# A change to a kernel

A Trainium2 kernel in raw Bass. Each change is traced through the code before it is run; then its result is given, and at the end why.

## The inputs

From the reference program:

~~~python
kernel_name = 'mk_macaron_d2_jaxref_r8_4f1001'
~~~

The reference program's inputs, by name, type and shape:

~~~text
L0_attn_hidden_states: float32 [4, 1024, 256]
L0_attn_Wq: float32 [2048, 256]
L0_attn_bq: float32 [2048]
L0_attn_Wk: float32 [512, 256]
L0_attn_bk: float32 [512]
L0_attn_Wv: float32 [512, 256]
L0_attn_bv: float32 [512]
L0_attn_Wo: float32 [256, 2048]
L0_ffn_weight: float32 [256, 256]
L0_ffn_bias: float32 [256]
L1_attn_w_qkv: float32 [256, 6144]
L1_attn_w_out: float32 [2048, 256]
L1_ffn_Wr: float32 [256, 1]
L1_ffn_br: float32 [1]
L1_ffn_W1: float32 [256, 1024]
L1_ffn_b1: float32 [1024]
L1_ffn_W2: float32 [1024, 256]
L1_ffn_b2: float32 [256]
~~~

## The kernel

This version passes the check below. Parts that the changes do not touch are left out, as marked.

~~~python
import concourse.bass as bass
from concourse import mybir
from contextlib import ExitStack
F32 = mybir.dt.float32
F32R = mybir.dt.float32r
BF16 = mybir.dt.bfloat16
ALU = mybir.AluOpType
ACT = mybir.ActivationFunctionType
AX = mybir.AxisListType
P = 128
B, S, D = 4, 1024, 256
KT = D // P
TB = S // P
NT = B * TB
H, HD = 16, 128
KVH = 4
GQ = H // KVH
CH = 512
NC = S // CH
TC = CH // P
# ... lines 21 to 28 left out
def split3(nc, out, ah, al, bh, bl, start, stop):
    nc.tensor.matmul(out, al, bh, start=start, stop=False)
    nc.tensor.matmul(out, ah, bh, start=False, stop=False)
    return nc.tensor.matmul(out, ah, bl, start=False, stop=stop)
FIRST, MID, LAST, TAIL, AHEAD = "first", "mid", "last", "tail", "ahead"
class Shared:
    def __init__(self, nc, ctx):
        def sb(name, shape, dt):
            return ctx.enter_context(nc.sbuf_tensor(name, shape, dt))
        self.x = sb("x_resident", [P, NT, D], F32)
        self.ident = sb("ident", [P, P], F32)
# ... lines 40 to 45 left out
        self.stats = sb("ln_stats", [P, LNT, 6], F32)
# ... lines 47 to 49 left out
        self.rstd = sb("ln_rstd", [P, LNT], F32)
        self.nc = nc
        self.sems = []
    def sem(self, name):
        self.sems.append(self.nc.alloc_semaphore(name=name))
        return self.sems[-1]
# ... lines 56 to 61 left out
        def sb(name, shape, dt):
            return ctx.enter_context(nc.sbuf_tensor(name, shape, dt))
# ... lines 64 to 70 left out
        ps_s = ctx.enter_context(nc.psum_tensor("ps_s", [P, D], F32))
        s_x, s_w, s_id, s_v, s_t = (sh.sem(n) for n in ("u_x", "u_w", "u_ident", "u_dve", "u_pe"))
# ... lines 73 to 122 left out
def aggregate(nc, dve, sh, s_mv, g, n=TB):
    mean_e, m2_e, mean_o, m2_o = (sh.stats[:, 0:n, i] for i in (1, 2, 4, 5))
    nc.vector.tensor_tensor(sh.agg[:, 0, 0:n], mean_e, mean_o, ALU.subtract).then_inc(s_mv, 1)
    nc.vector.tensor_tensor(sh.agg[:, 1, 0:n], mean_e, mean_o, ALU.add).then_inc(s_mv, 1)
    nc.vector.tensor_tensor(sh.agg[:, 2, 0:n], m2_e, m2_o, ALU.add)
    dve.wait_ge(s_mv, 5 * g + 2)
    nc.vector.scalar_tensor_tensor(sh.agg[:, 3, 0:n], sh.agg[:, 0, 0:n], 0.25, sh.agg[:, 0, 0:n],
                                   ALU.mult, ALU.mult).then_inc(s_mv, 1)
    nc.vector.tensor_scalar(sh.mean[:, 0:n], sh.agg[:, 1, 0:n], 0.5, None, ALU.mult).then_inc(s_mv, 1)
    dve.wait_ge(s_mv, 5 * g + 3)
    nc.vector.scalar_tensor_tensor(sh.var[:, 0:n], sh.agg[:, 2, 0:n], 1.0 / D, sh.agg[:, 3, 0:n],
                                   ALU.mult, ALU.add).then_inc(s_mv, 1)
def layernorm_tile(nc, sh, out, x_tile, j):
    return nc.vector.tensor_scalar(out, x_tile, sh.mean[:, j:j + 1], sh.rstd[:, j:j + 1], ALU.subtract, ALU.mult)
def x_tile(sh, t):
    return sh.x[:, bass.ds(t, 1), :].rearrange("p a d -> p (a d)")
# ... lines 139 to 141 left out
        def sb(name, shape, dt):
            return ctx.enter_context(nc.sbuf_tensor(f"{tag}_{name}", shape, dt))
        xn = sb("xn", [P, G, D], F32)
        amax = sb("amax", [P, G], F32)
        scale = sb("scale", [P, 2, G], F32)
# ... lines 147 to 151 left out
        ps_t = [ctx.enter_context(nc.psum_tensor(f"{tag}_ps_t{i}", [P, 4, KT, P], BF16)) for i in range(2)]
# ... lines 153 to 276 left out
        self.stats, self.mv, self.eps, self.rstd = (sh.sem(f"{tag}_{n}") for n in ("stats", "mv", "eps", "rstd"))
def ln_statistics(nc, dve, sh, ln, g, tile0, n=TB):
    for j in range(n):
        nc.vector.bn_stats(sh.stats[:, j, :], x_tile(sh, tile0 + j)).then_inc(ln.stats, 1)
    dve.wait_ge(ln.stats, g * n + n)
    aggregate(nc, dve, sh, ln.mv, g, n)
def ln_rstd(nc, pool, sh, ln, g, n=TB):
    pool.wait_ge(ln.mv, 5 * g + 5)
    nc.gpsimd.tensor_tensor(sh.rstd[:, 0:n], sh.var[:, 0:n], sh.eps[:, 0:n], ALU.add).then_inc(ln.eps, 1)
    pool.wait_ge(ln.eps, g + 1)
    nc.gpsimd.tensor_tensor(sh.rstd[:, 0:n], sh.rstd[:, 0:n], sh.mhalf[:, 0:n], ALU.pow).then_inc(ln.rstd, 1)
def linear_attention_phase(nc, sh, kv_w, kv_b, q_w, out_w):
# ... lines 289 to 294 left out
    with ExitStack() as ctx:
        def sb(name, shape, dt):
            return ctx.enter_context(nc.sbuf_tensor(f"li_{name}", shape, dt))
        def pair(name, shape):
            return sb(f"{name}_hi", shape, F32R), sb(f"{name}_lo", shape, F32R)
        def sem(name):
            return sh.sem(f"li_{name}")
        xn = sb("xn", [P, TB, D], F32)
        xh, xl = pair("xnT", [P, KT, S])
        wh, wl = pair("wkv", [P, KT, 2 * KV])
# ... lines 305 to 315 left out
        bias = sb("bias", [P, 2, 2], F32)
        norm = sb("norm", [P, TC], F32)
        rnorm = sb("rnorm", [P, TC], F32)
        zero = sb("zero", [P, KT * HD], F32)
        ps_a = [ctx.enter_context(nc.psum_tensor(f"li_ps_a{i}", [P, 2 * CH], F32)) for i in range(2)]
        ps_y = ctx.enter_context(nc.psum_tensor("li_ps_y", [P, 4, CH], F32))
        ln = Ln(sh, "li")
        s_w, s_wh, s_wl, s_ones, s_xn, s_xT, s_xh, s_xl = (sem(n) for n in (
            "w", "wh", "wl", "ones", "xn", "xT", "xh", "xl"))
        s_kv, s_z, s_u, s_e, s_phik = (sem(n) for n in ("kv", "z", "u", "e", "phik"))
        s_kh, s_kl, s_vh, s_vl = (sem(n) for n in ("kh", "kl", "vh", "vl"))
# ... lines 327 to 331 left out
        s_q, s_uq, s_eq, s_f, s_ph, s_pl, s_y, s_norm, s_rn, s_x = (sem(n) for n in (
            "q", "uq", "eq", "f", "ph", "pl", "y", "norm", "rn", "x"))
# ... lines 334 to 338 left out
        def values(kv, t):
            return kv[:, t, KV:].rearrange("p (a b) -> p a b", a=2)[:, :, 0:2 * HD]
        def steps(eng, b, step, after=None):
# ... lines 342 to 509 left out
            def normalise(b, c):
                dve.wait_ge(ln.rstd, b + 1)
                for j in range(c * TC, (c + 1) * TC):
                    last = layernorm_tile(nc, sh, xn[:, j, :], x_tile(sh, b * TB + j), j)
                last.then_inc(s_xn, 1)
# ... lines 515 to 668 left out
def routed_ffn_phase(nc, sh, tag, a):
    JUNK = 4
    with ExitStack() as ctx:
        def sb(name, shape, dt):
            return ctx.enter_context(nc.sbuf_tensor(f"{tag}_{name}", shape, dt))
        def pair(name, shape):
            return sb(f"{name}_hi", shape, F32R), sb(f"{name}_lo", shape, F32R)
        def sem(name):
            return sh.sem(f"{tag}_{name}")
        xn = sb("xn", [P, NT, D], F32)
        w_raw = sb("w_raw", [P, KT * DFF], F32)
        w1h, w1l = pair("w1", [P, KT, DFF])
        w2h, w2l = pair("w2", [P, FT, D])
        zero = sb("zero", [P, KT * DFF // 4], F32)
# ... lines 683 to 688 left out
        before = sb("before", [P, P], F32)
# ... lines 690 to 694 left out
        nmax = sb("nmax", [P, B], F32)
# ... lines 696 to 703 left out
        half = sb("half", [P, NC, TC, D], F32)
# ... lines 705 to 711 left out
        ps_r = [ctx.enter_context(nc.psum_tensor(f"{tag}_ps_r{i}", [P, S], F32)) for i in range(2)]
        ps_t = [ctx.enter_context(nc.psum_tensor(f"{tag}_ps_t{i}", [P, 4, P], F32)) for i in range(2)]
        ps_f = ctx.enter_context(nc.psum_tensor(f"{tag}_ps_f", [P, KT, TOPK], F32))
        ps_z = ctx.enter_context(nc.psum_tensor(f"{tag}_ps_z", [P, 2, TB], F32))
        ln = Ln(sh, tag)
        s_w1, s_w2, s_small, s_const, s_io, s_wsplit = (sem(n) for n in ("w1", "w2", "small", "const", "io", "wsplit"))
        s_xn, s_dot, s_l, s_r, s_nm, s_cnt, s_cmp, s_rank, s_sel, s_hot = (sem(n) for n in (
            "xn", "dot", "l", "r", "nm", "cnt", "cmp", "rank", "sel", "hot"))
        s_half = sem("half")
        s_part, s_col = sem("part"), sem("col")
        s_e, s_es, s_z, s_zs, s_zi, s_wt = (sem(n) for n in ("e", "es", "z", "zs", "zi", "wt"))
        s_f, s_fh, s_fl, s_t, s_hotT = (sem(n) for n in ("f", "fh", "fl", "t", "hotT"))
        s_h, s_g, s_gh, s_gl, s_o, s_ob, s_oh, s_ol, s_y, s_x = (sem(n) for n in (
# ... lines 725 to 729 left out
        def _(sp):
# ... lines 731 to 738 left out
        def _(pool):
# ... lines 740 to 751 left out
            def add_half(b):
                for c in range(NC):
                    pool.wait_ge(s_half, NC * b + c + 1)
                    at = slice(b * TB + TC * c, b * TB + TC * c + TC)
                    last = nc.gpsimd.tensor_tensor(sh.x[:, at, :], half[:, c], sh.x[:, at, :], ALU.add)
                last.then_inc(s_x, 1)
            def split(raw, high, low, count):
                n = zero.shape[1]
                for i in range(4):
                    nc.gpsimd.tensor_tensor(high[:, i * n:(i + 1) * n], raw[:, i * n:(i + 1) * n], zero[:],
                                            ALU.add).then_inc(s_wsplit, 1)
                pool.wait_ge(s_wsplit, count + 4)
                nc.gpsimd.tensor_tensor(low, raw[:], high.bitcast(F32), ALU.subtract).then_inc(s_wsplit, 1)
# ... lines 765 to 777 left out
        def _(dve):
# ... lines 779 to 798 left out
            def compare(b):
# ... lines 800 to 805 left out
                for j in range(TB):
                    t = b * TB + j
                    own = logit[:, t:t + 1]
# ... lines 809 to 833 left out
            def gathered(b):
                bt = slice(b * TB, (b + 1) * TB)
                at = (slice(None), slice(None), slice(b * TOPK, (b + 1) * TOPK))
# ... lines 837 to 864 left out
            for k in range(FT):
                dve.wait_ge(s_gh, k + 1)
                nc.vector.tensor_tensor(gl[:, k, :], g[:, k % 2, :], gh[:, k, :].bitcast(F32), ALU.subtract).then_inc(s_gl, 1)
            dve.wait_ge(s_wt, B)
            def output(b):
                dve.wait_ge(s_o, b + 1)
                if b >= 2:
                    dve.wait_ge(s_ol, b - 1)
                nc.vector.tensor_tensor(o[:, b % 2, :], ps_t[b % 2][:].rearrange("p a b -> p (a b)")[:, 0:D], b2[:],
                                        ALU.add).then_inc(s_ob, 1)
                dve.wait_ge(s_oh, b + 1)
                nc.vector.tensor_tensor(ol[:, b % 2, :], o[:, b % 2, :], oh[:, b % 2, :].bitcast(F32),
                                        ALU.subtract).then_inc(s_ol, 1)
            def scatter(b):
                for j in range(TB):
# ... lines 880 to 882 left out
                    src = ps_r[j // 4][:, (j % 4) * D:(j % 4 + 1) * D]
                    last = nc.vector.scalar_tensor_tensor(sh.x[:, t, :], src, weight[:, t:t + 1], sh.x[:, t, :],
# ... lines 885 to 894 left out
        def _(act):
            def rows(b):
                bt = slice(b * TB, (b + 1) * TB)
                act.wait_ge(s_nm, b + 1)
                nc.scalar.activation(ex[:, bt], logit[:, bt], ACT.Exp, bias=nmax[:, b:b + 1]).then_inc(s_e, 1)
                act.wait_ge(s_f, b + 1)
                nc.scalar.activation(fh[:, :, b * TOPK:(b + 1) * TOPK], ps_f[:], ACT.Copy).then_inc(s_fh, 1)
                for c in range(2):
                    act.wait_ge(s_t, 2 * b + c + 1)
                    nc.scalar.activation(hotT[:, b * TB + 4 * c:b * TB + 4 * c + 4, :], ps_t[c][:], ACT.Copy).then_inc(s_hotT, 1)
            def halve(b):
                for c in range(NC):
                    act.wait_ge(s_xn, TB * b + TC * c + TC)
                    if b:
                        act.wait_ge(s_x, b)
                    at = slice(b * TB + TC * c, b * TB + TC * c + TC)
                    nc.scalar.activation(half[:, c], xn[:, at, :], ACT.Copy, scale=0.5).then_inc(s_half, 1)
# ... lines 912 to 916 left out
            for k in range(FT):
# ... lines 918 to 920 left out
                nc.scalar.activation(g[:, k % 2, :], ps_r[(k % 4) // 2][:, (k % 2) * CH:(k % 2 + 1) * CH], ACT.Gelu,
                                     bias=b1[:, k:k + 1]).then_inc(s_g, 1)
                act.wait_ge(s_g, k + 1)
                nc.scalar.activation(gh[:, k, :], g[:, k % 2, :], ACT.Copy).then_inc(s_gh, 1)
            for b in range(B):
# ... lines 926 to 928 left out
                nc.scalar.activation(oh[:, b % 2, :], o[:, b % 2, :], ACT.Copy).then_inc(s_oh, 1)
        @block.tensor
        def _(pe):
            pe.wait_ge(s_const, 5 + TB)
            def rows(b):
# ... lines 934 to 976 left out
            for k in range(FT):
                if k >= 4:
                    pe.wait_ge(s_g, k - 3)
                out = ps_r[(k % 4) // 2][:, (k % 2) * CH:(k % 2 + 1) * CH]
                for i in range(KT):
                    last = split3(nc, out, w1h[:, i, k * P:(k + 1) * P], w1l[:, i, k * P:(k + 1) * P], fh[:, i, :], fl[:, i, :],
# ... lines 983 to 986 left out
            def output(b):
                if b >= 2:
                    pe.wait_ge(s_ob, b - 1)
                out = ps_t[b % 2][:].rearrange("p a b -> p (a b)")[:, 0:D]
                rs = slice(b * TOPK, (b + 1) * TOPK)
                for k in range(FT):
                    if b == 0:
                        pe.wait_ge(s_gl, k + 1)
                    last = split3(nc, out, gh[:, k, rs], gl[:, k, rs], w2h[:, k, :], w2l[:, k, :],
                                  start=(k == 0), stop=(k == FT - 1))
                last.then_inc(s_o, 1)
            def scatter(b):
                pe.wait_ge(s_ol, b + 1)
# ... lines 1000 to 1004 left out
                    nc.tensor.matmul(out, hotT[:, t, :], ol[:, b % 2, :], start=True, stop=False)
                    last = nc.tensor.matmul(out, hotT[:, t, :], oh[:, b % 2, :], start=False, stop=True)
                    if j % 2:
                        last.then_inc(s_y, 1)
            output(0)
            for b in range(B):
# ... lines 1011 to 1038 stand in the diff
        def pair(name, shape):
# ... lines 1040 to 1054 stand in the diff
        rsum = sb("row_sum", [P, 2, TB], F32)
        rinv = sb("row_inv", [P, 2, TB], F32)
        ps_s = [ctx.enter_context(nc.psum_tensor(f"at_ps_s{i}", [P, S], F32)) for i in range(2)]
        ps_t = ctx.enter_context(nc.psum_tensor("at_ps_t", [P, 4, P], F32))
        ps_o = ctx.enter_context(nc.psum_tensor("at_ps_o", [P, CH], F32))
# ... lines 1060 to 1229 stand in the diff
                                                negate=True).then_inc(s_max, 1)
# ... lines 1231 to 1372 stand in the diff
        setup_phase(nc, sh, a["x"], a["ffn_w"], a["ffn_b"])
        quant_ffn_phase(nc, sh, "qa")
        linear_attention_phase(nc, sh, a["lin_kv_w"], a["lin_kv_b"], a["lin_q_w"], a["lin_out_w"])
        sh.recycle()
        quant_ffn_phase(nc, sh, "qb")
        routed_ffn_phase(nc, sh, "fa", a)
# ... lines 1379 to 1381 left out
def kernel(**inputs):
    import numpy as np
    import concourse.bacc as bacc
    from concourse.bass_utils import run_bass_kernel_spmd as run
# ... lines 1386 to 1388 left out
    arrays = {
        "x": tr("L0_attn_hidden_states").reshape(B * S, D),
        "ffn_w": tr("L0_ffn_weight"),
        "ffn_b": tr("L0_ffn_bias"),
        "lin_kv_w": kv_w.reshape(2 * KVH * HD, KT, P).transpose(2, 1, 0).reshape(P, KT * 2 * KVH * HD),
        "lin_kv_b": np.concatenate([tr("L0_attn_bk"), tr("L0_attn_bv")]),
        "lin_q_w": np.concatenate([
            tr("L0_attn_Wq").reshape(H, HD, KT, P).transpose(0, 3, 2, 1).reshape(H, P, KT * HD),
            tr("L0_attn_bq").reshape(H, HD, 1)], axis=2),
        "lin_out_w": tr("L0_attn_Wo").reshape(D, KVH, GQ, HD).transpose(1, 3, 2, 0).reshape(KVH, HD, GQ * D),
# ... lines 1399 to 1417 left out
~~~

## The check

Each version is built for the chip and then run in the instruction-level simulator with its race detector on. The run must end, and the outputs must be finite and agree with the reference within bounds. A version can fail by a data race, a semaphore race, a deadlock, NaN or inf, wrong values, a read of memory that it has not written, or a refusal by the build. The simulator fills memory that was never written with NaN and refuses most reads of bytes that still belong to an earlier tile.

## Change 1, to the kernel above

~~~diff
--- before.py
+++ after.py
@@ -1011,28 +1011,45 @@
                 if b < B - 1:
                     output(b + 1)
                 scatter(b)
-JOBS = [(0, "K", 0), (0, "VT", 0), (1, "K", 1), (2, "Y", 0), (3, "Y", 1), (4, "VT", 1),
-        (4, "V", 0), (5, "Q", 0), (5, "V", 1), (6, "Y", 2), (7, "Y", 3), (7, "Q", 1)]
-LATE = {("V", 1)}
-def taken_in(mode, slot, late):
-    return [(bank, kind, part) for bank, at, kind, part in jobs_of(mode)
-            if slot is None or ((kind, part) in LATE) == late and slot == at + late]
-def jobs_of(mode):
-    has_last, has_next = mode in (MID, LAST, TAIL), mode in (FIRST, MID, AHEAD)
-    return [(k % 2, slot, kind, part) for k, (slot, kind, part) in enumerate(JOBS)
-            if (has_last if kind == "Y" else has_next)]
-def bank_before(mode, bank, kind, part):
-    before = {AHEAD: None, FIRST: AHEAD, MID: MID, LAST: MID, TAIL: LAST}[mode]
-    seen = [(b, k, p, 0) for b, _, k, p in jobs_of(mode)]
-    at = seen.index((bank, kind, part, 0))
-    seen = ([(b, k, p, 1) for b, _, k, p in jobs_of(before)] if before else []) + seen[:at]
-    seen = [(k, p, back) for b, k, p, back in seen if b == bank]
-    return seen[-1] if seen else None
-GB = 2
-UNITS = GB * H
+UNITS = B * H
 SC = float(HD) ** -0.5
+RING = 4
+NORM_UNIT, TURN_UNIT = 7, 9
+def attention_jobs():
+    order, place, highs = {}, {}, {}
+    for u in range(-1, UNITS + 1):
+        own, nxt, last = 0 <= u < UNITS, u + 1 < UNITS, u >= 1
+        h = u % H
+        rows = []
+        if nxt:
+            rows += [(0, "K", u + 1, 0, False), (1, "K", u + 1, 1, False)]
+        if last:
+            rows += [(2, "Y", u - 1, 0, False), (3, "Y", u - 1, 1, False)]
+        if own and u // H < B - 1 and TURN_UNIT <= h < TURN_UNIT + 4:
+            rows += [(3, "X", u // H + 1, h - TURN_UNIT, True)]
+        if u % 2 and nxt:
+            rows += [(4, "V", (u + 1) // 2, 0, False)]
+        if u % 2 == 0 and own:
+            rows += [(4, "V", u // 2, 2, False)]
+        if nxt:
+            rows += [(5, "Q", u + 1, 0, False)]
+        if u % 2 and nxt:
+            rows += [(5, "V", (u + 1) // 2, 1, own)]
+        if u % 2 == 0 and own:
+            rows += [(5, "V", u // 2, 3, True)]
+        if last:
+            rows += [(6, "Y", u - 1, 2, False), (7, "Y", u - 1, 3, False)]
+        if nxt:
+            rows += [(7, "Q", u + 1, 1, False)]
+        order[u] = rows
+        for _, kind, v, part, _ in rows:
+            place[kind, v, part] = len(place)
+            if kind != "Y":
+                highs[kind, v, part] = len(highs)
+    return order, place, highs
 def attention_phase(nc, sh, w_in):
     WK, WQ, WV, WO = 0, 1, 2, 3
+    order, place, highs = attention_jobs()
     with ExitStack() as ctx:
         def sb(name, shape, dt):
             return ctx.enter_context(nc.sbuf_tensor(f"at_{name}", shape, dt))
@@ -1040,15 +1057,16 @@
             return sb(f"{name}_hi", shape, F32R), sb(f"{name}_lo", shape, F32R)
         def sem(name):
             return sh.sem(f"at_{name}")
-        xh, xl = pair("xnT", [P, GB, KT, S])
-        wst = sb("w_raw", [P, 4, KT * HD], F32)
-        wh, wl = pair("w", [P, 4, KT * HD])
+        xh, xl = pair("xnT", [P, 2, KT, S])
+        xs = sb("xn", [P, 2, 2 * D], F32)
+        raw = sb("w_raw", [P, RING, KT * HD], F32)
+        wh, wl = pair("w", [P, 3, KT * HD])
+        wvh, wvl = pair("wv", [P, KT, 2 * HD])
         qh, ql = pair("q", [P, S])
         kh, kl = pair("k", [P, 2, S])
-        vT = sb("vT", [P, S], F32)
         zero = sb("zero", [P, D], F32)
-        vh, vl = pair("v", [P, 2, TB, HD])
-        prob = sb("prob", [P, 4, S], F32)
+        vh, vl = pair("v", [P, 2, TB, 2 * HD])
+        prob = sb("prob", [P, 2, S], F32)
         ph, pl = pair("probT", [P, 2, TB, CH])
         oh, ol = pair("oT", [P, CH])
         nmax = sb("neg_max", [P, TB], F32)
@@ -1060,170 +1078,179 @@
         ps_job = [ctx.enter_context(nc.psum_tensor(f"at_ps_job{i}", [P, CH], F32)) for i in range(2)]
         ln = Ln(sh, "at")
         s_zero = sem("zero")
-        s_xn, s_xT, s_xh, s_xl = (sem(n) for n in ("xn", "xT", "xh", "xl"))
-        s_wdma = [sem(f"wdma{i}") for i in range(4)]
-        s_wh, s_wl = ([sem(f"w{n}{i}") for i in range(4)] for n in "hl")
+        s_xn, s_xT, s_xh, s_xl, s_xs = (sem(n) for n in ("xn", "xT", "xh", "xl", "xs"))
+        s_raw = [sem(f"raw{i}") for i in range(RING)]
+        s_wh, s_split = sem("wh"), sem("split")
+        s_w = [sem(f"w{i}") for i in range(4)]
         s_score, s_max, s_exp, s_rinv = (sem(n) for n in ("score", "max", "exp", "rinv"))
         s_pT, s_ph, s_pl = (sem(n) for n in ("pT", "ph", "pl"))
         s_o, s_oh, s_ol = (sem(n) for n in ("o", "oh", "ol"))
-        s_made = {k: sem(f"made_{k}") for k in ("K", "Q", "V", "VT", "Y")}
-        s_high = {k: sem(f"high_{k}") for k in ("K", "Q", "V")}
-        s_taken = {k: sem(f"taken_{k}") for k in ("K", "Q", "V", "VT", "Y")}
-        parts = {"K": 2, "Q": 2, "V": 2, "VT": 2, "Y": 4}
+        s_made, s_high, s_taken = sem("made"), sem("high"), sem("taken")
         block = ctx.enter_context(nc.Block())
-        def unit_of(kind, u):
-            return u - 1 if kind == "Y" else u + 1
-        def sweep(eng, gi, unit):
-            u0 = gi * UNITS
-            unit(FIRST, u0, 0, gi)
-            unit(MID, u0 + 1, 1, gi)
-            for h in range(1, H - 1):
-                for b in range(GB):
-                    unit(MID, u0 + h * GB + b, b, gi)
-            unit(MID, u0 + UNITS - 2, 0, gi)
-            unit(LAST, u0 + UNITS - 1, 1, gi)
-            unit(TAIL, u0 + UNITS, 0, gi)
+        def bank(kind, v, part):
+            return ps_job[place[kind, v, part] % 2]
+        def weight_pieces():
+            yield from ((WK, 0), (WV, 0), (WV, 1), (WQ, 0), (WK, 1), (WQ, 1))
+            for u in range(UNITS):
+                if u + 2 < UNITS:
+                    yield WK, u + 2
+                    if u % 2 == 0:
+                        yield WV, u + 2
+                        yield WV, u + 3
+                yield WO, u
+                if u + 2 < UNITS:
+                    yield WQ, u + 2
         @block.sync
         def _(sp):
-            def load(h, part, n):
-                if n is not None:
-                    sp.wait_ge(s_wl[part], n)
-                sp.dma_start(wst[:, part, :], w_in[bass.ds(h, 1), :, part * D:(part + 1) * D]
-                             .rearrange("a p d -> p (a d)")).then_inc(s_wdma[part], 16)
-            for part in (WK, WV, WQ, WO):
-                load(0, part, None)
-            for h in range(1, H):
-                for part in (WK, WV, WQ, WO):
-                    load(h, part, h)
-            for h in range(0, H):
-                for part in (WK, WV, WQ, WO):
-                    load(h, part, h + H)
+            for n, (part, v) in enumerate(weight_pieces()):
+                if n >= RING:
+                    sp.wait_ge(s_split, n - RING + 1)
+                sp.dma_start(raw[:, n % RING, :], w_in[v % H, :, part * D:(part + 1) * D]).then_inc(s_raw[n % RING], 16)
         @block.gpsimd
         def _(pool):
-            def split(part, n, used, count):
-                pool.wait_ge(s_wdma[part], 16 * n + 16)
-                if count is not None:
-                    pool.wait_ge(used, count)
-                nc.gpsimd.tensor_tensor(wh[:, part, :], wst[:, part, :], zero[:], ALU.add).then_inc(s_wh[part], 1)
-                pool.wait_ge(s_wh[part], n + 1)
-                nc.gpsimd.tensor_tensor(wl[:, part, :], wst[:, part, :], wh[:, part, :].bitcast(F32),
-                                        ALU.subtract).then_inc(s_wl[part], 1)
             nc.gpsimd.memset(zero[:], 0.0).then_inc(s_zero, 1)
             pool.wait_ge(s_zero, 1)
-            for gi in range(0, 2):
-                ln_rstd(nc, pool, sh, ln, gi, GB * TB)
-                n = gi * H
-                split(WK, n, None, None)
-                split(WV, n, None, None)
-                split(WQ, n, None, None)
-                split(WO, n, None, None)
-                for h in range(1, H):
-                    m = gi * H + h
-                    done = GB * m
-                    split(WK, m, s_made["K"], parts["K"] * done)
-                    split(WV, m, s_made["VT"], parts["VT"] * done)
-                    split(WQ, m, s_made["Q"], parts["Q"] * done)
-                    split(WO, m, s_made["Y"], parts["Y"] * done)
+            ln_rstd(nc, pool, sh, ln, 0)
+            zero3 = zero[:].rearrange("p (k d) -> p k d", k=KT)
+            for n, (part, v) in enumerate(weight_pieces()):
+                pool.wait_ge(s_raw[n % RING], 16 * (n // RING) + 16)
+                if part == WV:
+                    hi, lo = (w[:, :, (v % 2) * HD:(v % 2 + 1) * HD] for w in (wvh, wvl))
+                    src, nil = raw[:, n % RING, :].rearrange("p (k d) -> p k d", k=KT), zero3
+                    if v >= 2:
+                        pool.wait_ge(s_made, place["V", v // 2 - 1, 3] + 1)
+                else:
+                    at = min(part, 2)
+                    hi, lo, src, nil = wh[:, at, :], wl[:, at, :], raw[:, n % RING, :], zero[:]
+                    if v >= 1:
+                        kind, last = {WK: ("K", 1), WQ: ("Q", 1), WO: ("Y", 3)}[part]
+                        pool.wait_ge(s_made, place[kind, v - 1, last] + 1)
+                nc.gpsimd.tensor_tensor(hi, src, nil, ALU.add).then_inc(s_wh, 1)
+                pool.wait_ge(s_wh, n + 1)
+                nc.gpsimd.tensor_tensor(lo, src, hi.bitcast(F32), ALU.subtract).then_inc(s_w[part], 1)
+                pool.wait_ge(s_w[part], v + 1)
+                nc.gpsimd.sem_inc(s_split, 1)
+                if part == WK and v - 2 >= 0 and (v - 2) % H == NORM_UNIT and v // H < B - 1:
+                    ln_rstd(nc, pool, sh, ln, v // H + 1)
         @block.scalar
         def _(act):
             def probT_high(u, i, half):
                 act.wait_ge(s_pT, 2 * TB * u + 2 * i + half + 1)
                 nc.scalar.activation(ph[:, i // TC, 4 * half:4 * half + 4, (i % TC) * P:(i % TC + 1) * P],
                                      ps_t[:], ACT.Copy).then_inc(s_ph, 1)
-            def job_high(mode, u, parity, slot, late=False):
-                for bank, kind, part in taken_in(mode, slot, late):
-                    if kind == "Y":
+            def job_high(u, slot, late=False):
+                for at, kind, v, part, behind in order[u]:
+                    if kind == "Y" or behind != late or slot not in (None, at + late):
                         continue
-                    v = unit_of(kind, u)
-                    vpar = 1 - parity
-                    act.wait_ge(s_made[kind], parts[kind] * v + part + 1)
-                    src = ps_job[bank][:]
-                    if kind == "VT":
-                        nc.scalar.activation(vT[:, part * CH:(part + 1) * CH], src, ACT.Copy).then_inc(s_taken[kind], 1)
-                    elif kind == "K":
-                        nc.scalar.activation(kh[:, vpar, part * CH:(part + 1) * CH], src, ACT.Copy).then_inc(s_high[kind], 1)
+                    act.wait_ge(s_made, place[kind, v, part] + 1)
+                    src = bank(kind, v, part)[:]
+                    if kind == "K":
+                        nc.scalar.activation(kh[:, v % 2, part * CH:(part + 1) * CH], src, ACT.Copy).then_inc(s_high, 1)
                     elif kind == "Q":
-                        nc.scalar.activation(qh[:, part * CH:(part + 1) * CH], src, ACT.Copy, scale=SC).then_inc(s_high[kind], 1)
+                        nc.scalar.activation(qh[:, part * CH:(part + 1) * CH], src, ACT.Copy, scale=SC).then_inc(s_high, 1)
+                    elif kind == "V":
+                        nc.scalar.activation(vh[:, v % 2, 2 * part:2 * part + 2, :].rearrange("p a b -> p (a b)"),
+                                             src, ACT.Copy).then_inc(s_high, 1)
                     else:
-                        nc.scalar.activation(vh[:, vpar, TC * part:TC * part + TC, :].rearrange("p a b -> p (a b)"),
-                                             src, ACT.Copy).then_inc(s_high[kind], 1)
+                        nc.scalar.activation(xh[:, v % 2, :, 2 * P * part:2 * P * (part + 1)],
+                                             src.rearrange("p (k t) -> p k t", k=KT), ACT.Copy).then_inc(s_high, 1)
             def out_high(u, half):
                 act.wait_ge(s_o, 2 * u + half + 1)
                 nc.scalar.activation(oh[:], ps_o[:], ACT.Copy).then_inc(s_oh, 1)
-            def unit(mode, u, parity, gi):
-                has_last, has_own = mode != FIRST, mode != TAIL
+            def unit(u):
+                has_last, has_own = u >= 1, u < UNITS
                 for slot in range(TB):
                     back, i = (u - 1, slot + TB - 2) if slot < 2 else (u, slot - 2)
                     turned = has_last if slot < 2 else has_own
                     if turned:
                         probT_high(back, i, 0)
-                    job_high(mode, u, parity, slot, late=True)
+                    job_high(u, slot, late=True)
                     if turned:
                         probT_high(back, i, 1)
                     if has_own:
                         act.wait_ge(s_max, TB * u + slot + 1)
-                        nc.scalar.activation(prob[:, slot % 4, :], ps_s[slot % 2][:], ACT.Exp, bias=nmax[:, slot:slot + 1],
-                                             accum_out=rsum[:, parity, slot:slot + 1]).then_inc(s_exp, 1)
+                        nc.scalar.activation(prob[:, slot % 2, :], ps_s[slot % 2][:], ACT.Exp, bias=nmax[:, slot:slot + 1],
+                                             accum_out=rsum[:, u % 2, slot:slot + 1]).then_inc(s_exp, 1)
                     if slot in (1, 5) and has_last:
                         out_high(u - 1, slot // TC)
-                    job_high(mode, u, parity, slot)
-            for gi in range(0, 2):
-                for c in range(NC * GB):
-                    act.wait_ge(s_xT, NC * GB * gi + c + 1)
-                    nc.scalar.activation(xh[:, c // NC, :, (c % NC) * CH:(c % NC + 1) * CH],
-                                         ps_s[c % 2][:].rearrange("p (k t) -> p k t", k=KT), ACT.Copy).then_inc(s_xh, 1)
-                job_high(AHEAD, gi * UNITS - 1, 1, None)
-                sweep(act, gi, unit)
+                    job_high(u, slot)
+            for c in range(NC):
+                act.wait_ge(s_xT, c + 1)
+                nc.scalar.activation(xh[:, 0, :, c * CH:(c + 1) * CH], ps_s[c][:].rearrange("p (k t) -> p k t", k=KT),
+                                     ACT.Copy).then_inc(s_xh, 1)
+            job_high(-1, None)
+            for u in range(UNITS + 1):
+                unit(u)
         @block.vector
         def _(dve):
             def probT_low(u, i, half):
                 dve.wait_ge(s_ph, 2 * TB * u + 2 * i + half + 1)
                 at = (slice(None), i // TC, slice(4 * half, 4 * half + 4), slice((i % TC) * P, (i % TC + 1) * P))
                 nc.vector.tensor_tensor(pl[at], ps_t[:], ph[at].bitcast(F32), ALU.subtract).then_inc(s_pl, 1)
-            def job_low(mode, u, parity, slot, gi, late=False):
-                for bank, kind, part in taken_in(mode, slot, late):
-                    if kind == "VT":
+            def job_low(u, slot, late=False):
+                for at, kind, v, part, behind in order[u]:
+                    if behind != late or slot not in (None, at + late):
                         continue
-                    v = unit_of(kind, u)
-                    vpar = 1 - parity
-                    src = ps_job[bank][:]
+                    src = bank(kind, v, part)[:]
                     if kind == "Y":
-                        dve.wait_ge(s_made[kind], parts[kind] * v + part + 1)
+                        dve.wait_ge(s_made, place[kind, v, part] + 1)
                         for j in range(2):
                             tile = 2 * part + j
-                            xt = x_tile(sh, gi * GB * TB + vpar * TB + tile)
-                            last = nc.vector.scalar_tensor_tensor(xt, src[:, j * D:(j + 1) * D], rinv[:, vpar, tile:tile + 1],
+                            xt = sh.x[:, v // H * TB + tile, :]
+                            last = nc.vector.scalar_tensor_tensor(xt, src[:, j * D:(j + 1) * D], rinv[:, v % 2, tile:tile + 1],
                                                                   xt, ALU.mult, ALU.add)
-                        last.then_inc(s_taken[kind], 1)
+                        last.then_inc(s_taken, 1)
                         continue
-                    dve.wait_ge(s_high[kind], parts[kind] * v + part + 1)
+                    dve.wait_ge(s_high, highs[kind, v, part] + 1)
                     if kind == "K":
-                        at_ = (slice(None), vpar, slice(part * CH, (part + 1) * CH))
-                        nc.vector.tensor_tensor(kl[at_], src, kh[at_].bitcast(F32), ALU.subtract).then_inc(s_taken[kind], 1)
+                        at_ = (slice(None), v % 2, slice(part * CH, (part + 1) * CH))
+                        nc.vector.tensor_tensor(kl[at_], src, kh[at_].bitcast(F32), ALU.subtract).then_inc(s_taken, 1)
                     elif kind == "Q":
                         at_ = (slice(None), slice(part * CH, (part + 1) * CH))
                         nc.vector.scalar_tensor_tensor(ql[at_], src, SC, qh[at_].bitcast(F32), ALU.mult,
-                                                       ALU.subtract).then_inc(s_taken[kind], 1)
-                    else:
-                        at_ = (slice(None), vpar, slice(TC * part, TC * part + TC))
+                                                       ALU.subtract).then_inc(s_taken, 1)
+                    elif kind == "V":
+                        at_ = (slice(None), v % 2, slice(2 * part, 2 * part + 2))
                         nc.vector.tensor_tensor(vl[at_].rearrange("p a b -> p (a b)"), src,
                                                 vh[at_].rearrange("p a b -> p (a b)").bitcast(F32),
-                                                ALU.subtract).then_inc(s_taken[kind], 1)
+                                                ALU.subtract).then_inc(s_taken, 1)
+                    else:
+                        at_ = (slice(None), v % 2, slice(None), slice(2 * P * part, 2 * P * (part + 1)))
+                        nc.vector.tensor_tensor(xl[at_], src.rearrange("p (k t) -> p k t", k=KT), xh[at_].bitcast(F32),
+                                                ALU.subtract).then_inc(s_taken, 1)
             def out_low(u, half):
                 dve.wait_ge(s_oh, 2 * u + half + 1)
                 nc.vector.tensor_tensor(ol[:], ps_o[:], oh[:].bitcast(F32), ALU.subtract).then_inc(s_ol, 1)
-            def inverse(u, parity, half):
+            def inverse(u, half):
                 dve.wait_ge(s_exp, TB * u + TC * half + TC)
-                at = (slice(None), parity, slice(TC * half, TC * half + TC))
+                at = (slice(None), u % 2, slice(TC * half, TC * half + TC))
                 nc.vector.reciprocal(rinv[at], rsum[at]).then_inc(s_rinv, 1)
-            def unit(mode, u, parity, gi):
-                has_last, has_own = mode != FIRST, mode != TAIL
+            def next_norm(u, slot):
+                b, h = u // H + 1, u % H
+                if b >= B:
+                    return
+                if h == NORM_UNIT:
+                    nc.vector.bn_stats(sh.stats[:, slot, :], sh.x[:, b * TB + slot, :]).then_inc(ln.stats, 1)
+                if h == NORM_UNIT + 1 and slot == 0:
+                    dve.wait_ge(ln.stats, TB * b + TB)
+                    aggregate(nc, dve, sh, ln.mv, b)
+                if TURN_UNIT <= h < TURN_UNIT + 4 and slot < 2:
+                    part = h - TURN_UNIT
+                    tile = 2 * part + slot
+                    if part == 0 and slot == 0:
+                        dve.wait_ge(ln.rstd, b + 1)
+                    if part >= 2 and slot == 0:
+                        dve.wait_ge(s_made, place["X", b, part - 2] + 1)
+                    layernorm_tile(nc, sh, xs[:, part % 2, slot * D:(slot + 1) * D], sh.x[:, b * TB + tile, :],
+                                   tile).then_inc(s_xs, 1)
+            def unit(u):
+                has_last, has_own = u >= 1, u < UNITS
                 for slot in range(TB):
                     back, i = (u - 1, slot + TB - 2) if slot < 2 else (u, slot - 2)
                     turned = has_last if slot < 2 else has_own
                     if turned:
                         probT_low(back, i, 0)
-                    job_low(mode, u, parity, slot, gi, late=True)
+                    job_low(u, slot, late=True)
                     if has_own:
                         dve.wait_ge(s_score, TB * u + slot + 1)
                         nc.vector.tensor_reduce(nmax[:, slot:slot + 1], ps_s[slot % 2][:], AX.X, ALU.max,
@@ -1231,142 +1258,142 @@
                     if turned:
                         probT_low(back, i, 1)
                     if slot == 0 and has_last:
-                        inverse(u - 1, 1 - parity, 1)
+                        inverse(u - 1, 1)
                     if slot == 4 and has_own:
-                        inverse(u, parity, 0)
+                        inverse(u, 0)
                     if slot == 2 and has_last:
                         dve.wait_ge(s_rinv, 2 * u)
                     if slot in (1, 5) and has_last:
                         out_low(u - 1, slot // TC)
-                    job_low(mode, u, parity, slot, gi)
-            for gi in range(0, 2):
-                tile0 = gi * GB * TB
-                ln_statistics(nc, dve, sh, ln, gi, tile0, GB * TB)
-                def normalise(c):
-                    for j in range(TC):
-                        last = layernorm_tile(nc, sh, prob[:, c, j * D:(j + 1) * D], x_tile(sh, tile0 + c * TC + j), c * TC + j)
-                    last.then_inc(s_xn, 1)
-                def input_low(c):
-                    dve.wait_ge(s_xh, NC * GB * gi + c + 1)
-                    at = (slice(None), c // NC, slice(None), slice((c % NC) * CH, (c % NC + 1) * CH))
-                    nc.vector.tensor_tensor(xl[at], ps_s[c % 2][:].rearrange("p (k t) -> p k t", k=KT),
-                                            xh[at].bitcast(F32), ALU.subtract).then_inc(s_xl, 1)
-                dve.wait_ge(ln.rstd, gi + 1)
-                normalise(0)
-                normalise(1)
-                for c in range(2, NC * GB):
-                    input_low(c - 2)
-                    normalise(c)
-                input_low(NC * GB - 2)
-                input_low(NC * GB - 1)
-                job_low(AHEAD, gi * UNITS - 1, 1, None, gi)
-                sweep(dve, gi, unit)
+                    job_low(u, slot)
+                    next_norm(u, slot)
+            ln_statistics(nc, dve, sh, ln, 0, 0)
+            dve.wait_ge(ln.rstd, 1)
+            for c in range(NC):
+                for j in range(TC):
+                    last = layernorm_tile(nc, sh, prob[:, c, j * D:(j + 1) * D], sh.x[:, c * TC + j, :], c * TC + j)
+                last.then_inc(s_xn, 1)
+            for c in range(NC):
+                dve.wait_ge(s_xh, c + 1)
+                at = (slice(None), 0, slice(None), slice(c * CH, (c + 1) * CH))
+                nc.vector.tensor_tensor(xl[at], ps_s[c][:].rearrange("p (k t) -> p k t", k=KT),
+                                        xh[at].bitcast(F32), ALU.subtract).then_inc(s_xl, 1)
+            job_low(-1, None)
+            for u in range(UNITS + 1):
+                unit(u)
         @block.tensor
         def _(pe):
-            def job(mode, u, parity, slot):
-                for bank, at, kind, part in jobs_of(mode):
+            def job(u, slot):
+                for at, kind, v, part, _ in order[u]:
                     if slot not in (None, at):
                         continue
-                    v = unit_of(kind, u)
-                    vpar = 1 - parity
-                    before = bank_before(mode, bank, kind, part)
-                    if before:
-                        k2, p2, back = before
-                        pe.wait_ge(s_taken[k2], parts[k2] * unit_of(k2, u - back) + p2 + 1)
-                    out = ps_job[bank][:]
-                    if kind in ("K", "Q", "VT"):
-                        wpart = {"K": WK, "Q": WQ, "VT": WV}[kind]
-                        if vpar == 0 and part == 0:
-                            pe.wait_ge(s_wl[wpart], v // GB + 1)
+                    n = place[kind, v, part]
+                    if n >= 2:
+                        pe.wait_ge(s_taken, n - 1)
+                    out = bank(kind, v, part)[:]
+                    if kind in ("K", "Q"):
+                        wpart, xpar = {"K": WK, "Q": WQ}[kind], v // H % 2
+                        if part == 0:
+                            pe.wait_ge(s_w[wpart], v + 1)
+                        if kind == "K" and part == 0 and v % H == 0 and v:
+                            pe.wait_ge(s_taken, place["X", v // H, 3] + 1)
                         for k in range(KT):
                             last = split3(nc, out, wh[:, wpart, k * HD:(k + 1) * HD], wl[:, wpart, k * HD:(k + 1) * HD],
-                                          xh[:, vpar, k, part * CH:(part + 1) * CH], xl[:, vpar, k, part * CH:(part + 1) * CH],
+                                          xh[:, xpar, k, part * CH:(part + 1) * CH], xl[:, xpar, k, part * CH:(part + 1) * CH],
                                           start=(k == 0), stop=(k == KT - 1))
                     elif kind == "V":
-                        pe.wait_ge(s_taken["VT"], 2 * v + part + 1)
-                        for j in range(TC):
-                            last = nc.tensor.transpose(out[:, j * P:(j + 1) * P],
-                                                       vT[:, part * CH + j * P:part * CH + (j + 1) * P], sh.ident[:])
+                        xpar = 2 * v // H % 2
+                        if part == 0:
+                            pe.wait_ge(s_w[WV], 2 * v + 2)
+                        for j in range(2):
+                            ts = slice((2 * part + j) * P, (2 * part + j + 1) * P)
+                            for k in range(KT):
+                                last = split3(nc, out[:, j * 2 * HD:(j + 1) * 2 * HD], xh[:, xpar, k, ts], xl[:, xpar, k, ts],
+                                              wvh[:, k, :], wvl[:, k, :], start=(k == 0), stop=(k == KT - 1))
+                    elif kind == "X":
+                        pe.wait_ge(s_xs, TB * (v - 1) + 2 * part + 2)
+                        for j in range(2):
+                            for k in range(KT):
+                                last = nc.tensor.transpose(out[:, k * 2 * P + j * P:k * 2 * P + (j + 1) * P],
+                                                           xs[:, part % 2, j * D + k * P:j * D + (k + 1) * P], sh.ident[:])
                     else:
                         if part % 2 == 0:
                             pe.wait_ge(s_ol, 2 * v + part // 2 + 1)
-                        if vpar == 0 and part == 0:
-                            pe.wait_ge(s_wl[WO], v // GB + 1)
+                        if part == 0:
+                            pe.wait_ge(s_w[WO], v + 1)
                         for j in range(2):
                             at_ = slice((2 * (part % 2) + j) * P, (2 * (part % 2) + j + 1) * P)
                             last = split3(nc, out[:, j * D:(j + 1) * D], oh[:, at_], ol[:, at_],
-                                          wh[:, WO, :], wl[:, WO, :], start=True, stop=True)
-                    last.then_inc(s_made[kind], 1)
-            def scores(u, parity, i):
+                                          wh[:, 2, :], wl[:, 2, :], start=True, stop=True)
+                    last.then_inc(s_made, 1)
+            def scores(u, i):
                 if i % TC == 0:
-                    pe.wait_ge(s_taken["Q"], 2 * u + i // TC + 1)
-                if i == 0:
-                    pe.wait_ge(s_taken["K"], 2 * u + 2)
+                    pe.wait_ge(s_taken, place["Q", u, i // TC] + 1)
                 at = slice(i * P, (i + 1) * P)
                 for c in range(NC):
                     ks = slice(c * CH, (c + 1) * CH)
-                    last = split3(nc, ps_s[i % 2][:, ks], qh[:, at], ql[:, at], kh[:, parity, ks], kl[:, parity, ks],
+                    last = split3(nc, ps_s[i % 2][:, ks], qh[:, at], ql[:, at], kh[:, u % 2, ks], kl[:, u % 2, ks],
                                   start=True, stop=True)
                 last.then_inc(s_score, 1)
             def turn(u, i, half):
                 for j in range(4):
                     kt = 4 * half + j
-                    last = nc.tensor.transpose(ps_t[:, j, :], prob[:, i % 4, kt * P:(kt + 1) * P], sh.ident[:])
+                    last = nc.tensor.transpose(ps_t[:, j, :], prob[:, i % 2, kt * P:(kt + 1) * P], sh.ident[:])
                 last.then_inc(s_pT, 1)
-            def values(u, parity, half, kt):
-                last = split3(nc, ps_o[:], vh[:, parity, kt, :], vl[:, parity, kt, :],
+            def values(u, half, kt):
+                ds = slice((u % 2) * HD, (u % 2 + 1) * HD)
+                last = split3(nc, ps_o[:], vh[:, u // 2 % 2, kt, ds], vl[:, u // 2 % 2, kt, ds],
                               ph[:, half, kt, :], pl[:, half, kt, :], start=(kt == 0), stop=(kt == TB - 1))
                 if kt == TB - 1:
                     last.then_inc(s_o, 1)
-            def unit(mode, u, parity, gi):
-                has_last, has_own = mode != FIRST, mode != TAIL
-                def values_part(slot, j):
-                    if slot < 2 and has_last:
-                        values(u - 1, 1 - parity, 0, 2 * (slot + 2) + j)
-                    elif 2 <= slot < 6 and has_last:
-                        if slot == 2 and j == 0:
-                            pe.wait_ge(s_pl, 2 * TB * u)
-                            pe.wait_ge(s_ol, 2 * u - 1)
-                        values(u - 1, 1 - parity, 1, 2 * (slot - 2) + j)
-                    elif slot >= 6 and has_own:
-                        if slot == 6 and j == 0:
-                            pe.wait_ge(s_pl, 2 * TB * u + 2 * TC)
-                            pe.wait_ge(s_taken["V"], 2 * u + 2)
-                            if has_last:
-                                pe.wait_ge(s_ol, 2 * u)
-                        values(u, parity, 0, 2 * (slot - 6) + j)
+            def values_part(u, slot, j):
+                if slot < 2 and u >= 1:
+                    if slot == 0 and j == 0:
+                        pe.wait_ge(s_taken, place["V", (u - 1) // 2, 3] + 1)
+                    values(u - 1, 0, 2 * (slot + 2) + j)
+                elif 2 <= slot < 6 and u >= 1:
+                    if slot == 2 and j == 0:
+                        pe.wait_ge(s_pl, 2 * TB * u)
+                        pe.wait_ge(s_ol, 2 * u - 1)
+                    values(u - 1, 1, 2 * (slot - 2) + j)
+                elif slot >= 6 and u < UNITS:
+                    if slot == 6 and j == 0:
+                        pe.wait_ge(s_pl, 2 * TB * u + 2 * TC)
+                        pe.wait_ge(s_taken, place["V", u // 2, 1] + 1)
+                        if u >= 1:
+                            pe.wait_ge(s_ol, 2 * u)
+                    values(u, 0, 2 * (slot - 6) + j)
+            def unit(u):
+                has_last, has_own = u >= 1, u < UNITS
                 for slot in range(TB):
                     back, i = (u - 1, slot + TB - 2) if slot < 2 else (u, slot - 2)
                     turned = has_last if slot < 2 else has_own
                     if turned:
                         pe.wait_ge(s_exp, TB * back + i + 1)
-                        if slot >= 3 or has_last:
+                        if 2 * TB * back + 2 * i:
                             pe.wait_ge(s_pl, 2 * TB * back + 2 * i)
                         turn(back, i, 0)
                     if has_own:
-                        if slot >= 2 or has_last:
+                        if TB * u + slot >= 2:
                             pe.wait_ge(s_exp, TB * u + slot - 1)
-                        scores(u, parity, slot)
-                    values_part(slot, 0)
+                        scores(u, slot)
+                    values_part(u, slot, 0)
                     if turned:
                         pe.wait_ge(s_pl, 2 * TB * back + 2 * i + 1)
                         turn(back, i, 1)
-                    values_part(slot, 1)
-                    job(mode, u, parity, slot)
-            for gi in range(0, 2):
-                for c in range(NC * GB):
-                    pe.wait_ge(s_xn, NC * GB * gi + c + 1)
-                    if c >= 2:
-                        pe.wait_ge(s_xl, NC * GB * gi + c - 1)
-                    for j in range(TC):
-                        for k in range(KT):
-                            last = nc.tensor.transpose(ps_s[c % 2][:, k * CH + j * P:k * CH + (j + 1) * P],
-                                                       prob[:, c, j * D + k * P:j * D + (k + 1) * P], sh.ident[:])
-                    last.then_inc(s_xT, 1)
-                pe.wait_ge(s_xl, NC * GB * gi + NC)
-                job(AHEAD, gi * UNITS - 1, 1, None)
-                pe.wait_ge(s_xl, NC * GB * gi + NC * GB)
-                sweep(pe, gi, unit)
+                    values_part(u, slot, 1)
+                    job(u, slot)
+            for c in range(NC):
+                pe.wait_ge(s_xn, c + 1)
+                for j in range(TC):
+                    for k in range(KT):
+                        last = nc.tensor.transpose(ps_s[c][:, k * CH + j * P:k * CH + (j + 1) * P],
+                                                   prob[:, c, j * D + k * P:j * D + (k + 1) * P], sh.ident[:])
+                last.then_inc(s_xT, 1)
+            pe.wait_ge(s_xl, NC)
+            job(-1, None)
+            for u in range(UNITS + 1):
+                unit(u)
 def build(nc, a, out):
     with ExitStack() as ctx:
         sh = Shared(nc, ctx)
~~~

### Trace

1. Hunks in order.
 - `JOBS`, `taken_in`, `jobs_of` and `bank_before` give way to `attention_jobs()`, with `UNITS = B * H` = 64.
 - Buffers: `xs`, `wvh`/`wvl` are new, and `wst` becomes `raw` at the same size. `w` goes from 4 to 3 parts, `vT` goes, `v` widens to `2 * HD`, and `prob` goes from 4 to 2 slots.
 - Semaphores: single `s_made`, `s_high`, `s_taken`; `s_raw` ×4, `s_w` ×4, `s_wh`, `s_split`, `s_xs`.
 - SP and Pool walk `weight_pieces()`.
 - ACT and DVE get kind "X", and DVE gets `next_norm`.
 - PE computes V directly, without the transpose through `vT`.

2. Does the order on each engine match `place`? For u = -1, `-1 % 2` is 1, so the rows are K0, K1, V0.0, Q0.0, V0.1, Q0.1, with `behind` False throughout; `job_*( -1, None)` takes them all. For u = 9 the rows are K, K, Y0, Y1, X(1,0), V, Q, V(behind), Y2, Y3, Q. DVE takes X at slot 4 with `late=True`, before the V row of slot 4, and V at slot 6 before Y2. That is the order of `place`. Unit 64 has only the four Y rows. The counters agree.

3. Is a job bank overwritten early? PE has `if n >= 2: pe.wait_ge(s_taken, n - 1)`, which is job n-2 taken, and bank n%2 was its bank. DVE raises `s_taken` after ACT raised `s_high`. A "Y" is read by DVE alone. Each bank is 2 KiB. This closes at that wait.

4. Can these waits form a cycle? In slot 3, X needs Y0 taken, which DVE does in slot 2. In slot 5, V needs the slot 4 V, and Q needs X when X is there. In slot 7, Y3 needs the late V, taken in slot 6, and Q needs Y2. In slot 0 of the next unit, K needs Y3. Each lies in an earlier slot of DVE, so none waits on its own future.

5. Weight stream. Pieces 0 to 5 are K0, V0, V1, Q0, K1, Q1; u = 0 adds K2, V2, V3, O0, Q2; u = 1 adds K3, O1, Q3. Pool holds V2 until `place["V", 0, 3] + 1`, reached in unit 0 slot 5 from weights already split. O0 then arrives for Y in unit 1 slot 2, and Q2 for unit 1 slot 5. SP reuses ring slot n%4 after `s_split >= n - 3`, and `sem_inc` follows a wait on the completed low half. The last piece, n = 255, needs `s_raw[3]` = 1024, which 64 loads give.

6. Could the Pool norm block the weights? After piece K9, `ln_rstd(..., 1)` waits for `ln.mv` = 10, which comes from `aggregate` in unit 8 at slot 0. Pending are O7 (unit 8 slot 2) and Q9 (unit 8 slot 5). DVE reaches the end of slot 0 needing only K9, already split. No cycle. The same holds for g = 2 at K25 and g = 3 at K41; K57 is excluded by `v // H < B - 1`.

7. `prob` with two slots: before the exponential at slot s, ACT runs `probT_high(back, i, 1)`, which waits for both turns of row s-2, the former holder. In unit 0 the setup contents were read before `s_xT`. This closes.

8. V and Q data. V pair p gets parts 0, 1 in unit 2p-1 and 2, 3 in unit 2p. `values` waits for part 1 at slot 6 and part 3 at slot 0 of the next unit. `vh[v % 2]` was last read by the values of unit 2p-3, ending in unit 2p-2 slot 5, ahead of the new V job on PE. K of a unit precedes Q in `place`, so `scores` may wait on Q only. In V, `lhsT` is x transposed, [128, 128], and the moving operand is [128, 256], so two groups of 256 columns fill one bank; the first is complete before the second starts.

9. X data. `xs[:, part % 2]` is rewritten for parts 2 and 3 after `s_made` of part - 2; PE waits for `TB * (v - 1) + 2 * part + 2`, e.g. 2 for (1,0) and 24 for (3,3). K of batch b waits for `place["X", b, 3]`. Batch b-1's `xh` was last read before unit 16b, so its slot is free in h = 9 to 12. The source x tiles are those of the next batch, which no Y has touched yet. No fault here.

10. Space per partition, in bytes, of attention after the change: xnT 32768; xn 4096; w_raw 4096; w 6144; wv 4096; q 8192; k 16384; zero 1024; v 2·2·8·256·4 = 32768; prob 8192; probT 2·2·8·512·4 = 65536; oT 4096. The sum is 187392. `x_resident` is 32·256·4 = 32768 and stays allocated, giving 220160. `ident` adds 512, and the statistics and `rsum`/`rinv` some hundreds.

11. Compared with what? The Trainium skill's SBUF page gives 224 KiB active and about 208 KiB, 212992 bytes, usable after the 16 KiB descriptor scratch. The old version by the same count is 177152 + 32768 = 209920, leaving about 3,000 for the shared small buffers. The difference is xs +4096, w -2048, wv +4096, vT -4096, v +16384, prob -8192, or +10240. The new sum exceeds 212992 by 7168 before any small buffer. Could phase scoping help? The buffers all enter one `ExitStack` with `sh.x` live, so none is released. The line that builds the core object is left out, so a smaller scratch cannot be excluded; with the full 229376 the sum would fit.

12. Weighing: the semaphore protocol closes everywhere traced. The riskiest new ordering, the Pool norm between weight pieces, closes by K9 being split first. What remains is space: the doubled `v` pair takes the printed sum to 215 KiB against 208 KiB usable, met at build time on any schedule. The forecast is a refused allocation, with a pass possible if the scratch is not reserved.

Verdict before the run: the build refuses it (chance of passing: 33 in 100).

### Result

The version passed the check. It also gave the right result on a Trainium2 chip.

## Why change 1 passed

A near version failed with a data race:

~~~text
PsumBankConflict: PSUM bank conflict (core 0): PE WRITE(at_ps_job0) and the earlier DVE READ(at_ps_job0) both use PSUM bank 6, partitions 0-31, and nothing orders them: the earlier instruction is DVE instruction #1797 and engine PE is only synchronized with DVE instructions through #1796.
Prior Instruction I-13003 : DVE TensorTensor wait:S[at_high]>=5 out=[dt.float32r@at_v_lo_set+512:[[4096, 128], [1, 512]]] in=[dt.float32@at_ps_job0_set:[[512, 128], [1, 512]], dt.float32@at_v_hi_set+512:[[4096, 128], [1, 512]]] op=AluOpType.subtract  update:S[at_taken]++1
[cut]
~~~

From that version to this one:

~~~diff
--- before.py
+++ after.py
@@ -1035,5 +1035,5 @@
             rows += [(5, "Q", u + 1, 0, False)]
         if u % 2 and nxt:
-            rows += [(5, "V", (u + 1) // 2, 1, True)]
+            rows += [(5, "V", (u + 1) // 2, 1, own)]
         if u % 2 == 0 and own:
             rows += [(5, "V", u // 2, 3, True)]
@@ -1180,5 +1180,4 @@
                                      ACT.Copy).then_inc(s_xh, 1)
             job_high(-1, None)
-            job_high(-1, None, late=True)
             for u in range(UNITS + 1):
                 unit(u)
@@ -1281,5 +1280,4 @@
                                         xh[at].bitcast(F32), ALU.subtract).then_inc(s_xl, 1)
             job_low(-1, None)
-            job_low(-1, None, late=True)
             for u in range(UNITS + 1):
                 unit(u)
~~~

The easiest place to break was the set-up trip, u = -1. All jobs share one `s_taken`, and PE reuses a bank on `pe.wait_ge(s_taken, n - 1)`. That count is only meaningful if DVE takes jobs in the order of `place`; this rule comes from the code. At u = -1 the order is K0, K1, V0, Q0, V1, Q1, with places 0 to 5.

Here `own` is False, so `(5, "V", (u + 1) // 2, 1, own)` keeps V1 in its turn. The one call `job_low(-1, None)` takes all six in order.

The near version marked that row `True` and made a second call with `late=True`, so DVE took Q1 fifth and V1 sixth. Job 6, K for unit 1, uses bank 0 and waits for 5. Q1's increment met that while V1 (place 4, also bank 0) was still being read.

The message fits. The DVE read waits `S[at_high]>=5` (V1's `highs` is 4) and writes `at_v_lo_set+512`, which is part 1. PE is synchronized only through #1796, likely Q1's subtract. The PE instruction is not named; it is likely job 6.

Afterwards `own` is True, and slot 6 takes the late V before Y2 and Q1, so the order holds.

The trace in hindsight. Steps 11 and 12 went wrong: "215 KiB against 208 KiB usable, met at build time on any schedule". The byte sums recount correctly (220160 now, 209920 before). What was assumed is that this build reserves 16 KiB. The pass shows that 212992 was not its limit.

The SBUF page calls the reserve a SWDGE ring carveout. Step 11 itself noted that 229376 would fit. The old version's pass was no evidence for that limit.

Step 9 gives a wrong reason: X for batch b writes `v % 2`, the slot of batch b-2, while batch b-1 stays in the other slot and is still in use. The slot is free because b-2's last K, Q and V jobs run before unit 16(b-1).

Step 2 did close the real risk by finding `behind` False at u = -1, but did not quote `own` or say what a late V1 would break. Step 12 named the Pool norm as riskiest instead.

To carry over. When per-kind semaphores are merged into one count indexed by place, check on every trip, the set-up trip included, that the consuming engine takes jobs in exactly that order. Before forecasting a space refusal, check that the assumed reserve applies to this build.
